# A change to a kernel

A Trainium2 kernel in raw Bass. Each change is traced through the code before it is run; then its result is given, and at the end why.

## The inputs

From the reference program:

~~~python
kernel_name = 'mk_sandwich_d1_jaxref_r8_98fb61'
~~~

The reference program's inputs, by name, type and shape:

~~~text
L0_attn_x: float32 [1, 2048, 128]
L0_attn_W_hg: float32 [256, 128]
L0_attn_W_out: float32 [128, 128]
L0_ffn_wqkv: float32 [2, 128, 1536]
L0_ffn_q_scale: float32 [2, 64]
L0_ffn_k_scale: float32 [2, 64]
L0_ffn_wo: float32 [2, 512, 128]
L0_ffn_ln_g: float32 [2, 128]
L0_ffn_ln_b: float32 [2, 128]
L0_ffn_w1: float32 [2, 128, 682]
L0_ffn_b1: float32 [2, 682]
L0_ffn_w2: float32 [2, 341, 128]
L0_ffn_b2: float32 [2, 128]
~~~

## The kernel

This version passes the check below. Parts that the changes do not touch are left out, as marked.

~~~python
from contextlib import ExitStack
import numpy as np
import concourse.bass as bass
from concourse import mybir
F32 = mybir.dt.float32
F32R = mybir.dt.float32r
BF16 = mybir.dt.bfloat16
I32 = mybir.dt.int32
ALU = mybir.AluOpType
ACT = mybir.ActivationFunctionType
AX = mybir.AxisListType
P = 128
DIM = 128
N = 2048
HEADS, DH, WINDOW = 8, 64, 64
INNER = HEADS * DH
PAIRS = HEADS // 2
HID = int(DIM * 4 * 2 / 3)
DEPTH = 2
TILES = N // P
GT = 4
GROUPS = TILES // GT
GTOK = GT * P
LAST = DEPTH * GROUPS
CHUNKS = [(0, 128), (128, 128), (256, HID - 256)]
TAIL = HID - 256
TABW = 4 * DH
MASKED = -1.0e30
# ... lines 29 to 35 stand in the diff
    t = np.arange(N, dtype=np.float32)
    freqs = (t[:, None] * inv[None, :]).astype(np.float32).astype(np.float64)
    base = ((half + np.float32(0.4 * DH)) / np.float32(1.4 * DH)).astype(np.float32).astype(np.float64)
    power = (t.astype(np.float64) - N // 2) / float(WINDOW // 2)
    scale = base[None, :] ** power[:, None]
    cos, sin = np.cos(freqs), np.sin(freqs)
    both = lambda a, b: np.concatenate([a, b], axis=1)
    q, k = 8.0 * scale, 1.0 / scale
    return np.concatenate([both(cos * q, cos * q), both(sin * q, -sin * q),
                           both(cos * k, cos * k), both(sin * k, -sin * k)], axis=1).astype(np.float32)
def constant_block():
    r, c = np.arange(P)[:, None], np.arange(P)[None, :]
    a = r % WINDOW
    band = (c >= a) & (c <= a + WINDOW)
    first = band & ((r >= WINDOW) | (c >= WINDOW))
    m = lambda ok: np.where(ok, 0.0, MASKED)
    return np.concatenate([np.eye(P), m(band), m(first)], axis=1).astype(np.float32)
def sandwich_kernel(nc, x, w_hg_t, w_out_t, wqkv, wo, ln_g, ln_b, w1, b1, w2, b2,
                    tables, head_scales, consts, out):
    ctx = ExitStack()
    with ctx:
        def sb(name, shape, dt=F32):
            return ctx.enter_context(nc.sbuf_tensor(name, shape, dt))
        def sem(name):
            return ctx.enter_context(nc.semaphore(name))
        group_in = nc.dram_tensor("group_in", (LAST, 1 + GTOK, DIM), F32, kind="Internal").ap()
# ... lines 62 to 75 left out
        wqkv_raw = [sb(f"wqkv_raw{l}", [P, 3 * INNER]) for l in range(DEPTH)]
        wqkv_hi = [sb(f"wqkv_hi{l}", [P, 3 * INNER], F32R) for l in range(DEPTH)]
        w1_raw = [sb(f"w1_raw{l}", [P, 2 * HID]) for l in range(DEPTH)]
        w1_hi = [sb(f"w1_hi{l}", [P, 2 * HID], F32R) for l in range(DEPTH)]
        wqkv_lo = [sb(f"wqkv_lo{l}", [P, 3 * INNER], F32R) for l in range(DEPTH)]
        w1_lo = [sb(f"w1_lo{l}", [P, 2 * HID], F32R) for l in range(DEPTH)]
        wo_sb = [sb(f"wo_sb{l}", [P, 4, DIM]) for l in range(DEPTH)]
        w2_sb = [sb(f"w2_sb{l}", [P, 3, DIM]) for l in range(DEPTH)]
        lngb = [sb(f"lngb{l}", [P, 2]) for l in range(DEPTH)]
        b1_sb = [sb(f"b1_sb{l}", [P, 6]) for l in range(DEPTH)]
        head_scale = sb("head_scale", [P, TABW])
        x_in = sb("x_in", [P, TILES, DIM])
        normed = sb("normed", [P, TILES, DIM])
        act_t_hi = sb("act_t_hi", [P, GTOK], F32R)
        act_t_lo = sb("act_t_lo", [P, GTOK], F32R)
        coef_a = sb("coef_a", [P, GTOK])
        sig_gate = sb("sig_gate", [P, GTOK])
        sig_hidden = sb("sig_hidden", [P, GTOK])
        value_b = sb("value_b", [P, GTOK])
        scan_h = sb("scan_h", [P, GTOK])
        scan_carry = sb("scan_carry", [P, 1])
        h_tok = sb("h_tok", [P, GT, DIM])
        x_res = sb("x_res", [P, GT, DIM])
        tab_raw = sb("tab_raw", [P, GT, TABW])
        tab = sb("tab", [P, GT, TABW])
# ... lines 101 to 107 stand in the diff
        q_even = sb("q_even", [P, PAIRS, P])
        q_odd = sb("q_odd", [P, PAIRS, P])
        k_t = sb("k_t", [P, PAIRS, WINDOW + GTOK])
        v_tok = [sb(f"v_tok{i}", [P, INNER]) for i in range(GT)]
        v_mid = [sb(f"v_mid{i}", [P, INNER]) for i in range(GT)]
        neg_max = [sb(f"neg_max{i}", [P, HEADS]) for i in range(2)]
        row_sum = [sb(f"row_sum{i}", [P, HEADS]) for i in range(2)]
        inv_sum = sb("inv_sum", [P, HEADS])
        probs = sb("probs", [P, HEADS, P])
        probs_t = sb("probs_t", [P, HEADS, P])
        o_tok = sb("o_tok", [P, INNER])
        o_t = sb("o_t", [P, 4, P])
        x_attn = sb("x_attn", [P, GT + 1, DIM])
        x_early = sb("x_early", [P, 2, DIM])
        h2 = sb("h2", [P, GT, DIM])
        h2_t = sb("h2_t", [P, GTOK])
# ... lines 124 to 127 left out
        y_out = sb("y_out", [P, GT, DIM])
        stats = sb("stats", [P, TILES + GT, 6])
        mean_var = sb("mean_var", [P, TILES + GT, 2])
        shift = sb("shift", [P, TILES])
# ... lines 132 to 144 left out
        init_done = sem("init_done")
        consts_in, w_mix_in, w_ffn_in = sem("consts_in"), sem("w_mix_in"), sem("w_ffn_in")
        x_in_done = [sem(f"x_in_done{g}") for g in range(GROUPS)]
        w_big_in, hidden_read, x1_ready = sem("w_big_in"), sem("hidden_read"), sem("x1_ready")
        const_bf, w_mix_split, w_split = sem("const_bf"), sem("w_mix_split"), sem("w_split")
        zero_row, zeros_ready = sem("zero_row"), sem("zeros_ready")
        w_mix_high, w_high = sem("w_mix_high"), sem("w_high")
        xn_ready, xnt_done, xnt_hi, xnt_lo = sem("xn_ready"), sem("xnt_done"), sem("xnt_hi"), sem("xnt_lo")
        hg_done, sig_done, scan_done = sem("hg_done"), sem("sig_done"), sem("scan_done")
        mixed, mix_done, k_carried = sem("mixed"), sem("mix_done"), sem("k_carried")
        mix_act, shift_ready = sem("mix_act"), sem("shift_ready")
        early_moved = sem("early_moved")
        xf_ready, xf_stored = sem("xf_ready"), sem("xf_stored")
        h_in, tab_in = sem("h_in"), sem("tab_in")
        h_first_in, x_res_first = sem("h_first_in"), sem("x_res_first")
        res_in = [sem(f"res_in{i}") for i in range(GT)]
        v_mid_in = [sem(f"v_mid_in{i}") for i in range(GT)]
        tab_ready = sem("tab_ready")
        ht_done, ht_hi, ht_lo = sem("ht_done"), sem("ht_hi"), sem("ht_lo")
# ... lines 164 to 169 stand in the diff
        pv_done, o_ready, ot_done, ot_saved = sem("pv_done"), sem("o_ready"), sem("ot_done"), sem("ot_saved")
        wo_done, xa_ready = sem("wo_done"), sem("xa_ready")
        h2_in, carry_in, h2_ready = sem("h2_in"), sem("carry_in"), sem("h2_ready")
        h2t_done, h2t_saved, h2_split = sem("h2t_done"), sem("h2t_saved"), sem("h2_split")
        up_done, gelu_done, gated_done = sem("up_done"), sem("gelu_done"), sem("gated_done")
        down_done, y_read, y_ready = sem("down_done"), sem("y_read"), sem("y_ready")
        out_ready, stored = sem("out_ready"), sem("stored")
        FIRST_LAYER = 32 * GROUPS
        y_normed = sem("y_normed")
        dve_chain = sem("dve_chain")
        settled = {e.name: sem(f"settled_{e.name}") for e in (mybir.EngineType.SP, mybir.EngineType.DVE, mybir.EngineType.Pool)}
        block = ctx.enter_context(nc.Block())
        def need(eng, s, value):
            if isinstance(value, int) and value <= 0:
                return
            eng.wait_ge(s, value)
            if eng.engine == mybir.EngineType.SP and not isinstance(value, int):
                settle(eng)
        def settle(eng):
            eng.sem_inc(settled[eng.engine.name], 1)
        class At:
            def __init__(self, G, j, back, layer):
# ... lines 192 to 194 left out
                if isinstance(self.t, int):
                    self.valid = 0 <= self.t < DEPTH * TILES
                    self.layer = self.t // TILES
                    self.first = self.t % TILES == 0
                else:
                    self.valid, self.layer, self.first = True, layer, False
        def passes(eng, body, steps=None):
            body(-1, 0)
            body(0, 0)
            for layer in range(DEPTH):
                G0, G1 = GROUPS * layer + 1, GROUPS * (layer + 1) - 1
                if steps:
                    steps.enter()
                with eng.Fori(G0, G1) as G:
                    if steps:
                        steps.at(G - G0, CHAIN[layer])
                    body(G, layer)
                if steps:
                    steps.leave(G1 - G0)
                body(G1, layer)
                body(G1 + 1, layer)
        class Steps:
            def __init__(self, eng, s):
                self.eng, self.sem, self.base, self.n = eng, s, 0, 0
            def mark(self, ins):
                ins.then_inc(self.sem, 1)
                self.n += 1
            def catch_up(self):
                self.eng.wait_ge(self.sem, self.base + self.n)
            def link(self, ins):
                self.mark(ins)
                self.catch_up()
# ... lines 227 to 230 left out
            def leave(self, times):
                assert self.n == self.each, f"a pass of the loop has {self.n} steps"
                self.base, self.n = self.start + times * self.each, 0
        @block.sync
        def _(sp):
# ... lines 236 to 240 left out
            for l in range(DEPTH):
# ... lines 242 to 245 left out
            for l in range(DEPTH):
# ... lines 247 to 252 left out
                for part in range(2):
                    for c, (c0, cn) in enumerate(CHUNKS):
                        src = b1[l][part * HID + c0:part * HID + c0 + cn].rearrange("(p a) -> p a", a=1)
                        sp.dma_start(b1_sb[l][0:cn, 3 * part + c:3 * part + c + 1], src).then_inc(w_ffn_in, 16)
# ... lines 257 to 274 left out
            def load_h2(F):
                need(sp, xa_ready, GT * F + GT)
                need(sp, early_moved, F + 1)
                sp.dma_start(h2[0:1, :, 64:128], x_attn[P - 1:P, 0:GT, 64:128]).then_inc(h2_in, 16)
                sp.dma_start(h2[:, :, 0:64], x_attn[:, 1:GT + 1, 0:64]).then_inc(h2_in, 16)
                sp.dma_start(h2[1:113, :, 64:128], x_attn[0:112, 1:GT + 1, 64:128]).then_inc(h2_in, 16)
                sp.dma_start(h2[113:128, :, 64:128], x_attn[112:127, 1:GT + 1, 64:128]).then_inc(h2_in, 16)
# ... lines 282 to 286 left out
            def store(F, layer):
                if layer == 0:
# ... lines 289 to 292 left out
                else:
                    need(sp, out_ready, F - GROUPS + 1)
                    sp.dma_start(by_group(out)[F - GROUPS], y_out[:, :, :]).then_inc(stored, 16)
                need(sp, carry_in, 16 * (F + 1))
            def store_mixed(g):
                sp.dma_start(tiles_of(group_in[g, 1:1 + GTOK, :]), group_tiles(normed, g)).then_inc(xf_stored, 16)
                if not (isinstance(g, int) and g == GROUPS - 1):
                    src = normed[P - 1:P, GT * g + GT - 1, :]
                    sp.dma_start(group_in[g + 1, 0:1, :], src).then_inc(xf_stored, 16)
# ... lines 302 to 314 left out
            def body(G, layer):
                number = isinstance(G, int)
                for j in range(GT):
                    cur = At(G, j, 0, layer)
                    if j == 0 and not (number and not 0 <= G < LAST - 1):
                        load_tables(G + 1)
                        if layer == 0 or (number and G <= GROUPS):
# ... lines 322 to 325 left out
                    ffn = j == 0 and not (number and G < 1)
                    if ffn:
                        load_h2(G - 1)
                    if cur.valid and not (number and cur.t < GT):
                        load_residual(cur.group, cur.slot)
                    if cur.valid:
                        need(sp, pv_done, cur.t - 3)
                        need(sp, v_saved, cur.t + 1)
                        sp.dma_start(v_mid[cur.slot][0:64, :], v_tok[(cur.slot - 1) % GT][64:128, :]).then_inc(v_mid_in[cur.slot], 16)
                        sp.dma_start(v_mid[cur.slot][64:128, :], v_tok[cur.slot][0:64, :]).then_inc(v_mid_in[cur.slot], 16)
                    if ffn:
                        load_carry(G - 1)
                        if number and G == LAST:
                            store(LAST - 2, DEPTH - 1)
                if not (number and (G < 1 or G == LAST - 1)):
                    store(G - 1, (G - 1) // GROUPS if number else layer)
            passes(sp, body)
            sp.wait_ge(stored, FIRST_LAYER + 16 * GROUPS)
        @block.gpsimd
        def _(pool):
            pool.memset(zeros[:, :], 0.0).then_inc(zeros_ready, 1)
            pool.memset(q_even[:, :, :], 0.0).then_inc(init_done, 1)
            pool.memset(q_odd[:, :, :], 0.0).then_inc(init_done, 1)
            pool.memset(k_t[:, :, 0:WINDOW], 0.0).then_inc(k_carried, 1)
# ... lines 350 to 355 stand in the diff
                pool.wait_ge(w_high, 2 * l + 2)
                pool.tensor_tensor(wqkv_lo[l][:, :], wqkv_raw[l][:, :], wqkv_hi[l][:, :].bitcast(F32), ALU.subtract).then_inc(w_split, 1)
                pool.tensor_tensor(w1_lo[l][:, :], w1_raw[l][:, :], w1_hi[l][:, :].bitcast(F32), ALU.subtract).then_inc(w_split, 1)
            def add_mixed(g):
                if 0 < g < GROUPS - 1:
                    pool.wait_ge(mix_act, g)
                else:
                    pool.wait_ge(mix_done, 1 if g == 0 else 2)
                pool.tensor_tensor(group_tiles(x_in, g), group_tiles(x_in, g), group_tiles(normed, g), ALU.add).then_inc(x1_ready, 1)
            low_parts(0)
            for g in range(GROUPS):
                add_mixed(g)
            def scale_table(G, j):
                pool.wait_ge(tab_in, 32 * (G + 1))
                pool.tensor_tensor(tab[:, j, :], tab_raw[:, j, :], head_scale[:, :], ALU.mult).then_inc(tab_ready, 1)
# ... lines 371 to 376 stand in the diff
                    cur = At(G, j, 0, layer)
                    t = cur.t
                    if cur.valid:
                        pool.wait_ge(q_rot, 2 * (t + 1))
                        pool.wait_ge(k_rot, 2 * (t + 1))
                        need(pool, kt_done, t)
                        pool.tensor_tensor(rot[:, :, 0:32], rot_cos[:, :, 0:32], rot_sin[:, :, 32:64], ALU.add).then_inc(rot_added, 1)
# ... lines 384 to 389 stand in the diff
                        pool.tensor_tensor(rot[:, :, :], rot[:, :, :],
                                           rn[:, 0:2 * HEADS].unsqueeze(2).broadcast_to([P, 2 * HEADS, DH]),
                                           ALU.mult).then_inc(rot_scaled, 1)
                    if cur.valid and cur.slot == 0 and not (number and G < 0):
                        pool.wait_ge(k_saved, t)
                        pool.wait_ge(s_done, 2 * (t - GT + 1))
                        settle(pool)
                        if cur.first:
                            pool.memset(k_t[:, :, 0:WINDOW], 0.0).then_inc(k_carried, 1)
                        else:
                            pool.tensor_copy(k_t[:, :, 0:WINDOW], k_t[:, :, GTOK:GTOK + WINDOW]).then_inc(k_carried, 1)
                    if j == 3 and (G > GROUPS if number else layer == DEPTH - 1):
                        g = G - 1 - GROUPS
                        pool.wait_ge(y_normed, g + 1)
                        pool.tensor_tensor(y_out[:, :, :], y_out[:, :, :], group_tiles(x_in, g), ALU.add).then_inc(out_ready, 1)
            passes(pool, body)
        W_IN = 16 * DEPTH * 12
        @block.tensor
        def _(pe):
# ... lines 409 to 419 left out
            def mixer_project(g):
# ... lines 421 to 423 left out
                for n, b in enumerate((q_bank, k_bank)):
                    cols = slice(n * P, (n + 1) * P)
                    product3(b[:, :], w_hg_hi[:, cols], act_t_hi[:, :], w_hg_lo[:, cols], act_t_lo[:, :],
# ... lines 427 to 454 left out
            def transpose_qk(a):
                pe.wait_ge(rot_scaled, a.t + 1)
                for half, (b, ready) in enumerate(((qt_bank, qt_done), (kt_bank, kt_done))):
                    for p in range(PAIRS):
                        h = half * HEADS + 2 * p
                        last = pe.transpose(b[:, p * P:(p + 1) * P], rot[:, h:h + 2, :].rearrange("p h d -> p (h d)"), ident)
                    last.then_inc(ready, 1)
# ... lines 462 to 467 left out
            def project_qkv(a):
# ... lines 469 to 473 left out
                tok = slice(a.slot * P, (a.slot + 1) * P)
                for n, (b, ready) in enumerate(((q_bank, q_done), (k_bank, k_done), (v_bank, v_done))):
                    w = slice(n * INNER, (n + 1) * INNER)
# ... lines 477 to 479 left out
                    product3(b[:, :], act_t_hi[:, tok], wqkv_hi[a.layer][:, w],
                             act_t_lo[:, tok], wqkv_lo[a.layer][:, w]).then_inc(ready, 1)
# ... lines 482 to 486 left out
            def project_out(a):
                pe.wait_ge(ot_saved, a.t + 1)
                for c in range(4):
                    last = pe.matmul(misc_bank[:, 0:DIM], o_t[:, c, :], wo_sb[a.layer][:, c, :],
# ... lines 491 to 505 left out
            def mix_values(a):
# ... lines 507 to 510 left out
                pe.wait_ge(v_saved, min(a.t + 3, DEPTH * TILES) if isinstance(a.t, int) else a.t + 3)
                for h in range(HEADS):
                    cols = slice(h * DH, (h + 1) * DH)
                    for low, v in ((0, v_mid[a.slot]), (64, v_tok[a.slot])):
                        last = pe.matmul(o_bank[low:low + 64, cols], probs_t[:, h, low:low + 64], v[:, cols],
                                         start=True, stop=True)
                last.then_inc(pv_done, 1)
            def transpose_h2(F):
                pe.wait_ge(h2_ready, F + 1)
                for k in range(GT):
                    last = pe.transpose(h2t_bank[:, k * P:(k + 1) * P], h2[:, k, :], ident)
                last.then_inc(h2t_done, 1)
            def feed_forward(F, layer, t_now):
                taken = min(t_now, DEPTH * TILES) if isinstance(F, int) else t_now
                pe.wait_ge(h2t_saved, 2 * F + 1)
                for c, (c0, cn) in enumerate(CHUNKS):
                    if c == 1:
                        pe.wait_ge(q_rot, 2 * taken)
                        pe.wait_ge(k_rot, 2 * taken)
                        pe.wait_ge(squared, 2 * taken)
                    if c == 2:
                        pe.wait_ge(ot_saved, min(t_now - 3, DEPTH * TILES) if isinstance(F, int) else t_now - 3)
                        pe.wait_ge(xa_ready, min(t_now - 4, DEPTH * TILES) if isinstance(F, int) else t_now - 4)
                        pe.wait_ge(o_ready, min(t_now - 2, DEPTH * TILES) if isinstance(F, int) else t_now - 2)
                    for part, b in enumerate(up_bank[c]):
                        w = slice(part * HID + c0, part * HID + c0 + cn)
                        last = product3(b[0:cn, :], w1_hi[layer][:, w], h2_hi[:, :], w1_lo[layer][:, w], h2_lo[:, :],
                                        (h2_split, F + 1) if c == 0 and part == 0 else None)
                    last.then_inc(up_done, 1)
                for c, (c0, cn) in enumerate(CHUNKS):
                    pe.wait_ge(gated_done, 3 * F + c + 1)
                    for k in range(GT):
                        rows = cn + 1 if c == 2 else cn
                        last = pe.matmul(y_bank[:, k * P:(k + 1) * P], gated[0:rows, c, k * P:(k + 1) * P],
# ... lines 545 to 551 stand in the diff
            pe.wait_ge(w_split, 2)
            transpose_inputs(0)
            def body(G, layer):
                number = isinstance(G, int)
                if number and G == GROUPS - 1:
                    pe.wait_ge(w_high, 2 * DEPTH)
                    pe.wait_ge(w_split, 2 * DEPTH)
                for j in range(GT):
                    cur, prev, mid, done, after = (At(G, j, back, layer) for back in range(5))
                    ffn = j == 2 and not (number and G < 1)
                    if cur.valid:
                        project_qkv(cur)
                    if after.valid:
                        project_out(after)
                    if mid.valid:
                        transpose_probs(mid, 0)
                        transpose_probs(mid, 1)
                    if prev.valid:
                        if j == 3:
                            pe.wait_ge(y_read, G + 1)
                        transpose_qk(prev)
                    if done.valid:
                        transpose_o(done)
                    if mid.valid:
                        mix_values(mid)
                    if prev.valid:
                        pe.wait_ge(q_saved, 2 * (prev.t + 1))
                        pe.wait_ge(k_saved, prev.t + 1)
                    if j == 0 and not (number and not 0 <= G < LAST - 1):
# ... lines 581 to 583 left out
                    if prev.valid:
                        scores(prev, 0)
                        scores(prev, 1)
                    if ffn:
                        feed_forward(G - 1, (G - 1) // GROUPS if number else layer, cur.t + 1 if not number
                                     else min(cur.t + 1, DEPTH * TILES + 4))
            passes(pe, body)
        @block.scalar
        def _(act):
# ... lines 593 to 609 left out
            act.wait_ge(w_big_in, 32 * DEPTH)
            for l in range(DEPTH):
# ... lines 612 to 614 left out
            for n, m in enumerate(mask_bf):
                src = const[:, (n + 1) * P:(n + 2) * P]
                act.copy(m[:, :].rearrange("p (h k) -> p h k", h=GT),
                         src.unsqueeze(1).broadcast_to([P, GT, P])).then_inc(const_bf, 1)
            act.wait_ge(w_ffn_in, W_IN)
            def group_normalise(g, src):
                for k in range(GT):
                    t = GT * g + k
                    last = act.activation(normed[:, t, :], src(k), ACT.Identity, bias=shift[:, t:t + 1], scale=rn[:, t:t + 1])
# ... lines 624 to 639 left out
                    need(act, o_ready, a.t - 1)
                for h in range(4 * half, 4 * half + 4):
                    last = act.activation(probs[:, h, :], s_bank[half][:, (h % 4) * P:(h % 4 + 1) * P], ACT.Exp,
                                          bias=neg_max[a.par][:, h:h + 1], accum_out=row_sum[a.par][:, h:h + 1])
                last.then_inc(exp_done, 1)
            def body(G, layer):
                number = isinstance(G, int)
                for j in range(GT):
                    cur, prev, mid, done = (At(G, j, back, layer) for back in range(4))
                    if mid.valid:
                        exponentials(mid, 0)
                        exponentials(mid, 1)
                    if cur.valid:
                        act.wait_ge(v_done, cur.t + 1)
                        need(act, pv_done, cur.t - 3)
                        if not (number and cur.t < GT):
# ... lines 656 to 662 stand in the diff
                    if mid.valid:
                        act.wait_ge(pt_done, 2 * mid.t + 1)
                        need(act, pv_done, mid.t)
                        act.copy(probs_t[:, 0:4, :], pt_bank[0][:, :].rearrange("p (h t) -> p h t", h=4)).then_inc(pt_saved0, 1)
                        if j == 1:
                            act.wait_ge(pt_done, 2 * mid.t + 2)
                            act.copy(probs_t[:, 4:8, :], pt_bank[1][:, :].rearrange("p (h t) -> p h t", h=4)).then_inc(pt_saved1, 1)
                    if prev.valid:
                        act.wait_ge(qt_done, prev.t + 1)
                        need(act, s_done, 2 * prev.t)
                        act.copy(q_even[0:64, :, :], qt_bank[0:64, :].rearrange("p (c t) -> p c t", c=PAIRS)).then_inc(q_saved, 1)
                        act.copy(q_odd[64:128, :, :], qt_bank[64:128, :].rearrange("p (c t) -> p c t", c=PAIRS)).then_inc(q_saved, 1)
                        act.wait_ge(kt_done, prev.t + 1)
                        if prev.slot == GT - 1:
                            act.wait_ge(k_carried, prev.group + 1)
                        act.copy(k_t[:, :, WINDOW + prev.slot * P:WINDOW + (prev.slot + 1) * P],
                                 kt_bank[:, :].rearrange("p (c t) -> p c t", c=PAIRS)).then_inc(k_saved, 1)
                    if done.valid:
                        act.wait_ge(ot_done, done.t + 1)
                        need(act, wo_done, done.t)
                        act.copy(o_t[:, :, :], misc_bank[:, :].rearrange("p (c t) -> p c t", c=4)).then_inc(ot_saved, 1)
                    if j == 0 and not (number and not 0 <= G < LAST - 1):
                        save_inputs(G + 1)
                    if j == 2 and not (number and G < 1):
                        F = G - 1
                        l = F // GROUPS if number else layer
                        act.wait_ge(h2t_done, F + 1)
                        for dst in (h2_hi, h2_t):
                            act.activation(dst[:, :], h2t_bank[:, :], ACT.Identity, bias=lngb[l][:, 1:2],
# ... lines 692 to 698 left out
        def _(dve):
            steps = Steps(dve, dve_chain)
            link = steps.link
            def newton_seed(cols):
                steps.catch_up()
                steps.mark(dve.tensor_scalar(rn[:, cols].bitcast(I32), nw_x[:, cols].bitcast(I32), -0.5,
                                               float(RSQRT_SEED - 2 ** 30 - 2 ** 22), ALU.mult, ALU.add))
            def cubic_round(cols):
                steps.catch_up()
                link(dve.tensor_tensor(nw_t[:, cols], rn[:, cols], rn[:, cols], ALU.mult))
                link(dve.tensor_tensor(nw_t[:, cols], nw_t[:, cols], nw_x[:, cols], ALU.mult))
                link(dve.scalar_tensor_tensor(nw_t[:, cols], nw_t[:, cols], 5 / 3, nw_t[:, cols], ALU.add, ALU.mult))
                steps.mark(dve.scalar_tensor_tensor(rn[:, cols], nw_t[:, cols], 1.25, rn[:, cols], ALU.add, ALU.mult))
            def newton_square(cols):
                steps.catch_up()
                steps.mark(dve.scalar_tensor_tensor(nw_t[:, cols], rn[:, cols], 27 / 8, rn[:, cols], ALU.mult, ALU.mult))
            def newton_product(cols):
                steps.catch_up()
                steps.mark(dve.tensor_tensor(nw_t[:, cols], nw_t[:, cols], nw_x[:, cols], ALU.mult))
            def newton_update(cols):
                steps.catch_up()
                return dve.scalar_tensor_tensor(rn[:, cols], nw_t[:, cols], 9 / 4, rn[:, cols], ALU.add, ALU.mult)
            def newton_round(cols):
                newton_square(cols)
                newton_product(cols)
                return newton_update(cols)
            def group_stats(g, src):
                for k in range(GT):
                    last = dve.bn_stats(stats[:, GT * g + k, :], src(k))
                return last
            def inverse_deviations(g0, g1):
                cols = slice(GT * g0, GT * g1)
                for t in range(GT * g0, GT * g1):
                    last = dve.bn_aggr(mean_var[:, t, :], stats[:, t, :])
                link(last)
                steps.mark(dve.tensor_scalar(nw_x[:, cols], mean_var[:, cols, 1], LN_EPS, -0.5, ALU.add, ALU.mult))
                newton_seed(cols)
                cubic_round(cols)
                steps.mark(newton_round(cols))
                steps.catch_up()
            def group_shift(g0, g1):
                cols = slice(GT * g0, GT * g1)
                dve.scalar_tensor_tensor(shift[:, cols], mean_var[:, cols, 0], -1.0, rn[:, cols],
                                         ALU.mult, ALU.mult).then_inc(shift_ready, 1)
            def group_normalise(g, src, at=None):
                for k in range(GT):
                    t = GT * (g if at is None else at) + k
                    last = dve.tensor_scalar(normed[:, GT * g + k, :], src(k), mean_var[:, t, 0:1], rn[:, t:t + 1],
                                             ALU.subtract, ALU.mult)
# ... lines 748 to 751 left out
            def mixer_values(g):
                dve.wait_ge(sig_done, 3 * g + 3)
                link(dve.tensor_scalar(sig_hidden[:, :], sig_hidden[:, :], 0.5, None, ALU.min))
                dve.scalar_tensor_tensor(value_b[:, :], q_bank[:, :], 0.0, sig_hidden[:, :], ALU.max, ALU.add).then_inc(hidden_read, 1)
            def mixer_scan(g, carry):
                dve.wait_ge(hidden_read, g + 1)
                link(dve.tensor_tensor(value_b[:, :], value_b[:, :], sig_gate[:, :], ALU.mult))
                need(dve, mixed, g)
                dve.tensor_tensor_scan(scan_h[:, :], coef_a[:, :], value_b[:, :], scan_carry[:, 0:1] if carry else 0.0,
                                       ALU.mult, ALU.add).then_inc(scan_done, 1)
# ... lines 762 to 766 left out
            link(group_stats(0, tile_of(0)))
# ... lines 768 to 772 left out
            link(last)
# ... lines 774 to 787 left out
            link(last)
# ... lines 789 to 795 left out
            link(group_stats(spare, tile_of(0)))
# ... lines 797 to 802 left out
            link(last)
            inverse_deviations(1, GROUPS)
            group_shift(1, GROUPS)
            def split_inputs(G):
                dve.wait_ge(ht_hi, G + 1)
                need(dve, v_done, GT * G)
                dve.tensor_tensor(act_t_lo[:, :], ht_bank[:, :], act_t_hi[:, :].bitcast(F32), ALU.subtract).then_inc(ht_lo, 1)
            split_inputs(0)
            def rotate(a):
                dve.wait_ge(tab_ready, a.t + 1)
                need(dve, rot_added, 2 * a.t)
                for n, (b, ready, done) in enumerate(((q_bank, q_done, q_rot), (k_bank, k_done, k_rot))):
                    dve.wait_ge(ready, a.t + 1)
                    src = b[:, :].rearrange("p (h d) -> p h d", h=HEADS)
                    for m, dst in enumerate((rot_cos, rot_sin)):
                        table = tab[:, a.slot, (2 * n + m) * DH:(2 * n + m + 1) * DH]
                        dve.tensor_tensor(dst[:, n * HEADS:(n + 1) * HEADS, :], src,
# ... lines 820 to 828 stand in the diff
                link(last)
# ... lines 830 to 839 stand in the diff
                                             ALU.subtract, ALU.mult)
                return last
            def save_probs(a):
                dve.wait_ge(pt_done, 2 * a.t + 2)
                need(dve, pv_done, a.t)
                dve.tensor_copy(probs_t[:, 4:8, :], pt_bank[1][:, :].rearrange("p (h t) -> p h t", h=4)).then_inc(pt_saved1, 1)
            def add_residual(a):
                dve.wait_ge(wo_done, a.t + 1)
                if isinstance(a.t, int) and a.t < GT:
                    dve.wait_ge(x_res_first, 16)
                else:
                    dve.wait_ge(res_in[a.slot], 16 * a.group)
                dst = x_early[:, a.slot, :] if a.slot < 2 else x_attn[:, a.slot + 1, :]
                dve.tensor_tensor(dst, misc_bank[:, 0:DIM], x_res[:, a.slot, :], ALU.add).then_inc(xa_ready, 1)
            def row_max(a, half):
                dve.wait_ge(s_done, 2 * a.t + 1 + half)
                need(dve, exp_done, 2 * (a.t - 1))
                src = s_bank[half][:, :].rearrange("p (h k) -> p h k", h=4)
                dve.tensor_reduce(neg_max[a.par][:, 4 * half:4 * half + 4], src, AX.X, ALU.max, negate=True).then_inc(max_ready, 1)
            def invert_sums(a):
                dve.wait_ge(exp_done, 2 * a.t + 2)
                steps.mark(dve.reciprocal(inv_sum[:, :], row_sum[a.par][:, :]))
            def divide_o(a):
                steps.catch_up()
                dve.wait_ge(pv_done, a.t + 1)
                need(dve, ot_done, a.t)
                dve.tensor_tensor(o_tok[:, :].rearrange("p (h d) -> p h d", h=HEADS),
                                  o_bank[:, :].rearrange("p (h d) -> p h d", h=HEADS),
                                  inv_sum[:, :].unsqueeze(2).broadcast_to([P, HEADS, DH]), ALU.mult).then_inc(o_ready, 1)
# ... lines 869 to 871 left out
            def gate(F, layer, c, cn):
                dve.wait_ge(gelu_done, 3 * F + c + 1)
                dve.scalar_tensor_tensor(gated[0:cn, c, :], up_bank[c][0][0:cn, :], b1_sb[layer][0:cn, c:c + 1],
                                         gelu_g[0:cn, c, :], ALU.add, ALU.mult).then_inc(gated_done, 1)
            def place_early(G):
                if not (isinstance(G, int) and G >= LAST):
                    dve.wait_ge(xa_ready, GT * G + 2)
                    dve.tensor_copy(x_attn[:, 1:3, :], x_early[:, :, :]).then_inc(early_moved, 1)
            def finish_group(F, layer):
                dve.wait_ge(down_done, F + 1)
                dve.wait_ge(stored, 16 + 32 * F if layer == 0 else FIRST_LAYER)
                add = dve.tensor_tensor(y[:, :, :], y_bank[:, :].rearrange("p (k d) -> p k d", k=GT),
                                        x_attn[:, 1:GT + 1, :], ALU.add)
                add.then_inc(y_read, 1)
                dve.wait_ge(y_read, F + 2)
                dve.wait_ge(carry_in, 16 * (F + 1))
                place_early(F + 1)
                if layer == 0:
                    dve.nop().then_inc(y_ready, 1)
            def body(G, layer):
                number = isinstance(G, int)
                for j in range(GT):
                    cur, prev, mid, done, after = (At(G, j, back, layer) for back in range(5))
                    norm, ffn = (j == n and not (number and G < 1) for n in (1, 2))
# ... lines 896 to 907 stand in the diff
                        row_max(mid, 1)
                    if cur.valid:
                        rotate(cur)
# ... lines 911 to 955 stand in the diff
                        split_h2(G - 1)
                    if j == 2:
                        if mid.valid:
                            invert_sums(mid)
                            divide_o(mid)
                        for half in range(2):
                            if prev.valid:
                                row_max(prev, half)
                    if ffn:
                        l = (G - 1) // GROUPS if number else layer
                        for c, (c0, cn) in enumerate(CHUNKS):
                            gate(G - 1, l, c, cn)
                        finish_group(G - 1, l)
                    elif j == 2 and number and G == 0:
                        dve.nop().then_inc(y_read, 1)
                        place_early(0)
            passes(dve, body, steps)
def kernel(L0_attn_x, L0_attn_W_hg, L0_attn_W_out, L0_ffn_wqkv, L0_ffn_q_scale, L0_ffn_k_scale, L0_ffn_wo,
# ... lines 974 to 976 left out
    tables = np.tile(rotary_tables().reshape(GROUPS, GT, P, TABW).transpose(0, 2, 1, 3), (DEPTH, 1, 1, 1))
# ... lines 978 to 994 left out
~~~

## The check

Each version is built for the chip and then run in the instruction-level simulator with its race detector on. The run must end, and the outputs must be finite and agree with the reference within bounds. A version can fail by a data race, a semaphore race, a deadlock, NaN or inf, wrong values, a read of memory that it has not written, or a refusal by the build. The simulator fills memory that was never written with NaN and refuses most reads of bytes that still belong to an earlier tile.

## Change 1, to the kernel above

~~~diff
--- before.py
+++ after.py
@@ -29,7 +29,7 @@
 LN_EPS = 1e-5
 NORM_FLOOR = 1e-24
 RSQRT_SEED = 0x5F3759DF
-CHAIN = {0: 43, 1: 46}
+CHAIN = {0: 5, 1: 6}
 def rotary_tables():
     half = np.arange(0, DH, 2, dtype=np.float32)
     inv = (np.float32(1.0) / np.power(np.float32(10000.0), half / np.float32(DH))).astype(np.float32)
@@ -101,7 +101,10 @@
         sq = sb("sq", [P, 2 * INNER])
         ss = sb("ss", [P, 2 * HEADS])
         rn = sb("rn", [P, 2 * HEADS + GT])
-        nw_x, nw_t = sb("nw_x", [P, 2 * HEADS + GT]), sb("nw_t", [P, 2 * HEADS + GT])
+        nw_x, nw_t = sb("nw_x", [P, TILES + GT]), sb("nw_t", [P, TILES + GT])
+        floored = sb("floored", [P, 2 * HEADS + GT])
+        minus_half = sb("minus_half", [P, 2 * HEADS])
+        eps = sb("eps", [P, GT])
         rot_cos = sb("rot_cos", [P, 2 * HEADS, DH])
         rot_sin = sb("rot_sin", [P, 2 * HEADS, DH])
         rot = sb("rot", [P, 2 * HEADS, DH])
@@ -164,6 +167,9 @@
         q_done, k_done, v_done = sem("q_done"), sem("k_done"), sem("v_done")
         q_rot, k_rot, squared, rn_ready = sem("q_rot"), sem("k_rot"), sem("squared"), sem("rn_ready")
         rot_added, rot_scaled = sem("rot_added"), sem("rot_scaled")
+        ss_ready, ss_floored = sem("ss_ready"), sem("ss_floored")
+        h2_var, h2_floored, h2_dev = sem("h2_var"), sem("h2_floored"), sem("h2_dev")
+        y_var, y_floored, y_dev = sem("y_var"), sem("y_floored"), sem("y_dev")
         qt_done, kt_done, q_saved, k_saved, v_saved = sem("qt_done"), sem("kt_done"), sem("q_saved"), sem("k_saved"), sem("v_saved")
         s_done, max_ready, exp_done = sem("s_done"), sem("max_ready"), sem("exp_done")
         pt_done, pt_saved0, pt_saved1 = sem("pt_done"), sem("pt_saved0"), sem("pt_saved1")
@@ -350,6 +356,8 @@
             pool.memset(v_tok[GT - 1][:, :], 0.0).then_inc(init_done, 1)
             pool.memset(x_attn[:, 0, :], 0.0).then_inc(init_done, 1)
             pool.memset(gated[:, 2, :], 1.0).then_inc(init_done, 1)
+            pool.memset(minus_half[:, :], -0.5).then_inc(init_done, 1)
+            pool.memset(eps[:, :], LN_EPS).then_inc(init_done, 1)
             pool.wait_ge(w_mix_high, 1)
             pool.tensor_tensor(w_hg_lo[:, :], w_hg_raw[:, :], w_hg_hi[:, :].bitcast(F32), ALU.subtract).then_inc(w_mix_split, 1)
             def low_parts(l):
@@ -371,6 +379,18 @@
             for j in range(GT):
                 scale_table(0, j)
             low_parts(1)
+            def norm_roots(t):
+                pool.wait_ge(ss_ready, t + 1)
+                settle(pool)
+                pool.tensor_scalar(floored[:, 0:2 * HEADS], ss[:, :], NORM_FLOOR, None, ALU.max).then_inc(ss_floored, 1)
+                pool.wait_ge(ss_floored, t + 1)
+                pool.tensor_tensor(rn[:, 0:2 * HEADS], floored[:, 0:2 * HEADS], minus_half[:, :], ALU.pow).then_inc(rn_ready, 1)
+            def deviation_roots(n, variance_in, floored_in, done):
+                pool.wait_ge(variance_in, n)
+                pool.tensor_tensor(floored[:, 2 * HEADS:], mean_var[:, 0:GT, 1], eps[:, :], ALU.add).then_inc(floored_in, 1)
+                pool.wait_ge(floored_in, n)
+                pool.tensor_tensor(rn[:, 2 * HEADS:], floored[:, 2 * HEADS:], minus_half[:, 0:GT], ALU.pow).then_inc(done, 1)
+            pool.wait_ge(init_done, 7)
             def body(G, layer):
                 number = isinstance(G, int)
                 for j in range(GT):
@@ -384,6 +404,12 @@
                         pool.tensor_tensor(rot[:, :, 32:64], rot_cos[:, :, 32:64], rot_sin[:, :, 0:32], ALU.add).then_inc(rot_added, 1)
                     if not (number and not 0 <= G < LAST - 1):
                         scale_table(G + 1, j)
+                    if cur.valid:
+                        norm_roots(t)
+                    if j == 1 and not (number and G < 1):
+                        deviation_roots(G, h2_var, h2_floored, h2_dev)
+                    if j == 3 and (G > GROUPS if number else layer == DEPTH - 1):
+                        deviation_roots(G - GROUPS, y_var, y_floored, y_dev)
                     if cur.valid:
                         pool.wait_ge(rn_ready, t + 1)
                         pool.wait_ge(rot_added, 2 * (t + 1))
@@ -545,7 +571,7 @@
                                          w2_sb[layer][0:rows, c, :], start=(c == 0 and k == 0), stop=(c == 2),
                                          skip_group_check=True)
                 last.then_inc(down_done, 1)
-            pe.wait_ge(init_done, 5)
+            pe.wait_ge(init_done, 7)
             pe.wait_ge(const_bf, 3)
             pe.wait_ge(w_ffn_in, W_IN)
             pe.wait_ge(w_high, 2)
@@ -656,7 +682,7 @@
                             moved = At(G, j, 3, layer)
                             act.wait_ge(v_mid_in[moved.slot], 32 * (moved.group + 1))
                         act.copy(v_tok[cur.slot][:, :], v_bank[:, :]).then_inc(v_saved, 1)
-                        need(act, rn_ready, cur.t)
+                        need(act, ss_ready, cur.t)
                         for n, (b, read) in enumerate(((q_bank, q_rot), (k_bank, k_rot))):
                             act.wait_ge(read, 2 * (cur.t + 1))
                             act.activation(sq[:, n * INNER:(n + 1) * INNER], b[:, :], ACT.Square).then_inc(squared, 1)
@@ -820,9 +846,9 @@
                                           table.unsqueeze(1).broadcast_to([P, HEADS, DH]), ALU.mult).then_inc(done, 1)
             def sum_squares(a):
                 dve.wait_ge(squared, 2 * (a.t + 1))
-                link(dve.tensor_reduce(ss[:, :], sq[:, :].rearrange("p (h d) -> p h d", h=2 * HEADS), AX.X, ALU.add))
-                steps.mark(dve.tensor_scalar(nw_x[:, 0:2 * HEADS], ss[:, :], NORM_FLOOR, -0.5, ALU.max, ALU.mult))
-            def variances(src):
+                need(dve, ss_floored, a.t)
+                dve.tensor_reduce(ss[:, :], sq[:, :].rearrange("p (h d) -> p h d", h=2 * HEADS), AX.X, ALU.add).then_inc(ss_ready, 1)
+            def variances(src, done):
                 settle(dve)
                 for k in range(GT):
                     last = dve.bn_stats(stats[:, k, :], src[:, k, :])
@@ -830,10 +856,9 @@
                 settle(dve)
                 for k in range(GT):
                     last = dve.bn_aggr(mean_var[:, k, :], stats[:, k, :])
-                link(last)
-                steps.mark(dve.tensor_scalar(nw_x[:, 2 * HEADS:], mean_var[:, 0:GT, 1], LN_EPS, -0.5, ALU.add, ALU.mult))
-            def normalise_tiles(dst, src):
-                steps.catch_up()
+                last.then_inc(done, 1)
+            def normalise_tiles(dst, src, ready, n):
+                dve.wait_ge(ready, n)
                 for k in range(GT):
                     col = 2 * HEADS + k
                     last = dve.tensor_scalar(dst[:, k, :], src[:, k, :], mean_var[:, k, 0:1], rn[:, col:col + 1],
@@ -896,12 +921,8 @@
                     final = j == 3 and (GROUPS < G != LAST - 1 if number else layer == DEPTH - 1)
                     if mid.valid and j != 3:
                         row_max(mid, 0)
-                    if prev.valid and j in (1, 2):
-                        newton_product(last_cols)
                     if done.valid and j != 3:
                         invert_sums(done)
-                    if prev.valid and j in (1, 2):
-                        newton_update(last_cols).then_inc(rn_ready, 1)
                     if done.valid and j != 3:
                         divide_o(done)
                     if mid.valid and j != 3:
@@ -911,45 +932,22 @@
                     if after.valid:
                         add_residual(after)
                     if j == 0 and number and G == LAST:
-                        cols = slice(2 * HEADS, 2 * HEADS + GT)
-                        variances(y)
-                        newton_seed(cols)
-                        cubic_round(cols)
-                        steps.mark(newton_round(cols))
+                        variances(y, y_var)
                         dve.wait_ge(stored, FIRST_LAYER + 16 * (LAST - 2 - GROUPS))
-                        normalise_tiles(y_out, y).then_inc(y_normed, 1)
+                        normalise_tiles(y_out, y, y_dev, LAST - 1 - GROUPS).then_inc(y_normed, 1)
                     if mid.valid and j != 1:
                         save_probs(mid)
                     if ffn:
-                        dve.wait_ge(rn_ready, min(cur.t, DEPTH * TILES) if number else cur.t)
-                        normalise_tiles(h2, h2).then_inc(h2_ready, 1)
+                        normalise_tiles(h2, h2, h2_dev, G).then_inc(h2_ready, 1)
                     if cur.valid:
                         sum_squares(cur)
                     if norm:
                         dve.wait_ge(h2_in, 64 * G)
-                        variances(h2)
+                        variances(h2, h2_var)
                     if final:
-                        variances(y)
-                    if cur.valid or norm or final:
-                        cols = slice(0 if cur.valid else 2 * HEADS, 2 * HEADS + (GT if norm or final else 0))
-                        if cur.valid:
-                            need(dve, rot_scaled, cur.t)
-                        else:
-                            dve.wait_ge(rot_scaled, DEPTH * TILES)
-                        newton_seed(cols)
-                        cubic_round(cols)
-                        if cur.valid and j in (0, 1):
-                            newton_square(cols)
-                            last_cols = cols
-                        elif cur.valid:
-                            newton_round(cols).then_inc(rn_ready, 1)
-                        else:
-                            steps.mark(newton_round(cols))
-                    if final:
-                        if cur.valid:
-                            dve.wait_ge(rn_ready, cur.t + 1)
+                        variances(y, y_var)
                         need(dve, stored, FIRST_LAYER + 16 * (G - 1 - GROUPS))
-                        normalise_tiles(y_out, y).then_inc(y_normed, 1)
+                        normalise_tiles(y_out, y, y_dev, G - GROUPS).then_inc(y_normed, 1)
                     if j == 0 and not (number and not 0 <= G < LAST - 1):
                         split_inputs(G + 1)
                     if ffn:
~~~

### Trace

1. The hunks, in order.
 - `CHAIN` goes from {43, 46} to {5, 6}: the `dve_chain` count per loop pass.
 - `nw_x`, `nw_t` keep their width under another name. New tensors are `floored` [P,20], `minus_half` [P,16] and `eps` [P,4].
 - Eight semaphores are added: `ss_ready`, `ss_floored` and the `h2_*` and `y_*` triples.
 - Pool gets two memsets on `init_done`, then `norm_roots`, `deviation_roots`, a wait for 7 and three calls in its body.
 - PE waits for `init_done` 7. ACT guards `sq` by `ss_ready`.
 - DVE: `sum_squares`, `variances` and `normalise_tiles` hand over to Pool. All Newton steps in the body go, with the waits on `rn_ready` and `rot_scaled`.

2. Does the chain count fit? In the old layer 0 pass, the four `invert_sums` mark 4, the four `sum_squares` mark 8, `variances` 3, four seeds 4, four cubic rounds 16 and four square/product pairs 8. The total is 43, which confirms the method. The final `variances` adds 3, giving 46. Now there are 4 reciprocals plus the one `link(last)` between `bn_stats` and `bn_aggr`, so 5, and 6 with `variances(y, y_var)`. The assertion in `leave` holds.

3. Widths: TILES + GT = 16 + 4 = 20, and 2*HEADS + GT = 20, so the prologue's use of `nw_x` is unchanged. The new tensors add 80 + 64 + 16 bytes per partition, a small growth.

4. `init_done`: q_even, q_odd, v_tok, x_attn and gated give the old 5. `minus_half` and `eps` make 7. Pool waits for 7 before `body`, so the constants are written before the first pow. All increments come from one queue, and PE's 7 is reachable.

5. Where is `cur`? The lines inside `At` are left out. `split_inputs(G + 1)` at j = 0 waits for `v_done` 4(G+1), and h2 of F = G-1 needs `xa_ready` 4G by j = 1, so the printed waits imply t = 4G + 3 + j - back. Tile 0 is then at G = -1, j = 1, and tile 31 at G = 7, j = 0.

6. Norm chain for tile 0: ACT squares, DVE waits `squared` 2, reduces to `ss` and raises `ss_ready` to 1. Pool waits 1, writes `floored[:, 0:16]`, waits its own `ss_floored` 1, and writes `rn[:, 0:16]` with `rn_ready` 1. It then waits `rn_ready` before scaling `rot`. A middle tile, t = 17: DVE waits `ss_floored` 17, so tile 16's `ss` has been read. ACT waits `ss_ready` 17 before it overwrites `sq`. Last tile: `ss_ready` 32 and `rn_ready` 32. Each self-dependency of Pool has a completion wait, as the Trainium skill's GPSIMD page asks when another core's partitions are read; here each core even stays in its own partitions.

7. Can Pool overwrite `rn` while the prologue's ACT `group_normalise` reads `rn[:, t:t+1]`? Pool needs `ss_ready` 1, DVE needs `squared` 2, and ACT issues those squares after its normalisation on a strict FIFO queue. DVE's own prologue reads precede its reduce. Closed. The previous tile's `rot` scaling also reads `rn`, but it is earlier on Pool, and the pow waits for the completion of the later `ss_floored` instruction.

8. h2 counts: DVE raises `h2_var` once per G from 1 to 8 at j = 1, after `h2_in` 64*G. Pool waits `h2_var` G at j = 1, and DVE waits `h2_dev` G at j = 2. Numbers agree at G = 1, 5 and 8. Could Pool's wait, which stands before `rot_scaled` of tile 4G+4, close a cycle? `load_h2` needs `xa_ready` 4G and `early_moved`. Tile 4G-1 leaves PE in `project_out` at j = 0, so nothing there needs the scaling of tile 4G+4. DVE's `sum_squares` precedes `variances`, which matches Pool's `norm_roots` before `deviation_roots`. No cycle.

9. y counts: DVE raises `y_var` at G = 5, G = 6, at G = 8 j = 0, and at G = 8 j = 3: four times. Its `y_dev` waits are 1, 2, 3, 4. Pool waits n = G - 4 at G = 5, 6, 7, 8. At G = 7, j = 3, Pool stalls for 3 until DVE reaches G = 8, j = 0. Before that DVE needs `add_residual` of tile 31. Pool has already given `rot_scaled` 32 at G = 7, j = 0, so PE and ACT can finish that tile. At G = 5, 6 DVE reaches `variances(y)` after `sum_squares`, with no need of the current tile's scaling; `finish_group` wrote `y` at j = 2. No deadlock. The `stored` waits keep their values.

10. Sharing of `mean_var[:, 0:4]`, `floored[:, 16:]` and `rn[:, 16:20]` by h2 and y: DVE raises `y_var` only after the `normalise_tiles` that waited for `h2_dev`, and the reverse holds for the next group. So Pool's reads are finished before `bn_aggr` rewrites `mean_var`, and DVE's reads of `rn` precede Pool's next pow. `normalise_tiles` lost `catch_up`, but `h2_dev` follows Pool's wait on the last `bn_aggr`, so the means are written too.

11. Did the removed DVE self-waits order something else? `inv_sum` is read by `divide_o(done)` and rewritten by `invert_sums(mid)` at j = 2; `sum_squares` used to link in between. In the passing code at G = 7, j = 2, `cur` is tile 33 and invalid, so no link stood between `divide_o` of tile 30 and the reciprocal of tile 31, and that version passes the race check. The stale hazard that the Trainium skill (VectorE) warns of is read-after-write. The read-after-write on `inv_sum` keeps `catch_up` before `divide_o`. `rot_cos` keeps `rot_added`, and `rot` keeps `kt_done`. Closed.

12. Values: the old cubic round converges to 2/3 of the root, since t = -0.5 gives 1.25 - 0.5833. The last round gives 27/8 * 4/9 * (-0.5) + 9/4 = 1.5, and 2/3 * 1.5 = 1. So the old `rn` was x^-0.5, and the new pow gives the same. The floor 1e-24 gives 1e12, finite, and LN_EPS keeps variances positive.

13. Operands: all are fp32 in SBUF, none in PSUM, and shapes are [P,16] or [P,4], the strided `mean_var[:, 0:GT, 1]` being [P,4]. Whether Pool's `tensor_tensor` takes `ALU.pow` is something the Trainium skill does not say; this stays the open risk of a build refusal.

14. Weighing: the counts, handshakes and reuse all close. The riskiest access is Pool's write of `rn[:, 2 * HEADS:]` shared by h2 and y, closed by `pool.wait_ge(variance_in, n)` together with DVE's `dve.wait_ge(ready, n)`. The forecast is a pass, with the legality of pow on Pool as the remaining doubt.

Verdict before the run: it passes the check (chance of passing: 77 in 100).

### Result

The version passed the check. It also gave the right result on a Trainium2 chip.

## Why change 1 passed

A near version deadlocked:

~~~text
DeadlockException: Deadlock detected!
simulate(): machine quiescent with 42 timeline(s) still parked — deadlock:
  core 0 I-1076: parked on SemWait { wait: SyncWait { sync_type: semaphore, id: 197, ant_name: Some("y_normed"), wait_mode: sem_ge_imm, wait_value: Some(3), wait_reg: None }, receive_overhead_ns: 35 }
  core 0 I-3732: parked on SemWait { wait: SyncWait { sync_type: semaphore, id: 185, ant_name: Some("h2_ready"), wait_mode: sem_ge_imm, wait_value: Some(8), wait_reg: None }, receive_overhead_ns: 29 }
[cut]
~~~

From that version to this one (the hunks that bear on the fault; 5 others are left out):

~~~diff
--- before.py
+++ after.py
@@ -394,6 +397,4 @@
                     cur = At(G, j, 0, layer)
                     t = cur.t
-                    if j == 0 and number and G == LAST:
-                        deviation_roots(LAST - 1 - GROUPS, y_var, y_floored, y_dev)
                     if cur.valid:
                         pool.wait_ge(q_rot, 2 * (t + 1))
@@ -408,5 +409,5 @@
                     if j == 1 and not (number and G < 1):
                         deviation_roots(G, h2_var, h2_floored, h2_dev)
-                    if j == 3 and (GROUPS < G != LAST - 1 if number else layer == DEPTH - 1):
+                    if j == 3 and (G > GROUPS if number else layer == DEPTH - 1):
                         deviation_roots(G - GROUPS, y_var, y_floored, y_dev)
                     if cur.valid:
~~~

The tightest place is the third second-layer group. Pool at G = 7, j = 3 issues `deviation_roots(G - GROUPS, ...)` and then `pool.wait_ge(y_normed, g + 1)`, with g = 7 - 1 - 4 = 2, so value 3. DVE raises `y_normed` to 3 only at G = 8, j = 0, after `normalise_tiles` has waited for `y_dev` 3. Pool must therefore issue the third deviation roots before that wait. The condition `G > GROUPS` includes G = 7 and keeps this order. Pool stalls on `y_var` 3, which DVE can still raise because tile 31 needs nothing further from Pool.

The near version used `GROUPS < G != LAST - 1`, which skips G = 7, and put the third call at `G == LAST`, j = 0. Pool then waited for `y_normed` 3 in front of the very instructions that DVE needed in order to produce it. The message shows a wait for `y_normed` value 3, which in the printed code is Pool's. The wait for `h2_ready` 8 is likely PE's `transpose_h2` for F = 7, because DVE is stuck at G = 8, j = 0 and never reaches the h2 normalisation at j = 2. The rule is from the code: one engine issues in order, so a wait must not precede the work it indirectly depends on. The message confirms it.

The trace in hindsight. The forecast was right. Step 9 decided it: Pool's roots for n = 3 come at G = 7, and DVE's matching `y_var` at G = 8, j = 0, needs nothing later from Pool. It did not test that the roots stand before Pool's wait for `y_normed` 3 in that same pass, which is the order the near version broke, and step 14 named the shared `rn` columns as the riskiest access instead. The pass settles step 13's doubt about `ALU.pow` on Pool; the result on the chip was right as well. Step 5 inferred the tile formula around left-out lines of `At`, and step 7 rested partly on ACT prologue lines not printed.

To carry over. When part of a pipelined step moves to another engine, check in the passes where the consumer runs one pass late that the helper engine issues that part before any wait of its own on the consumer's result.
